# A selective state-space layer and an attention layer, each with routed experts

A Trainium2 kernel in raw Bass, and a series of changes to it. Each change is traced through the code, then its result is given.

The kernel gives each engine its own instruction stream and orders the streams only by named semaphores, some of which the pool engine seeds at the start. In the state-space part it walks eight blocks of 256 tokens, with sixteen steps `s` per block, each covering two states `n` of one channel half `h`. Per step the scalar engine writes exponentials to `abar`, the tensor engine writes `DW` and, once per two steps, the broadcast rows `CB_` into PSUM banks, the vector engine scans and multiplies into `zb`, the pool engine adds the two states, and `y_sum` accumulates the result in PSUM. Within block `b` the engines also prepare block `b + 1` (`pro_x`, `pro1` to `pro3`, `pro_a` to `pro_c`, `pro_m`, `pro_bd`) and project block `b - 1` through `down` and `down_a`, alternating between two buffers by `par`. Expert layers and the attention part follow, with the second set of experts run over 48 slots of 128 rows.

## The inputs

The reference program's inputs, by name, type and shape:

~~~text
L0_attn_X: float32 [8, 256, 128]
L0_attn_ln_g: float32 [128]
L0_attn_ln_b: float32 [128]
L0_attn_W_up1: float32 [256, 128]
L0_attn_conv_w: float32 [256, 1, 4]
L0_attn_conv_b: float32 [256]
L0_attn_W_ll: float32 [288, 256]
L0_attn_b_ll: float32 [288]
L0_attn_A_log: float32 [256, 16]
L0_attn_W_up2: float32 [256, 128]
L0_attn_W_down: float32 [128, 256]
L0_attn_b_down: float32 [128]
L0_ffn_Wr: float32 [128, 8]
L0_ffn_W1: float32 [8, 128, 512]
L0_ffn_b1: float32 [8, 512]
L0_ffn_W2: float32 [8, 512, 128]
L0_ffn_b2: float32 [8, 128]
L1_attn_Wq: float32 [8, 16, 16]
L1_attn_Wk: float32 [8, 16, 16]
L1_attn_Wv: float32 [8, 16, 16]
L1_attn_W1: float32 [128, 128]
L1_attn_W2: float32 [128, 128]
L1_attn_gn_w: float32 [128]
L1_attn_gn_b: float32 [128]
L1_ffn_Wr: float32 [128, 16]
L1_ffn_br: float32 [16]
L1_ffn_W1: float32 [16, 128, 512]
L1_ffn_b1: float32 [16, 512]
L1_ffn_W2: float32 [16, 512, 128]
L1_ffn_b2: float32 [16, 128]
~~~

## The kernel

This version passes the check below. Parts that the changes do not touch are left out, as marked.

~~~python
from contextlib import ExitStack
import concourse.bass as bass
from concourse import mybir
F32 = mybir.dt.float32
BF16 = mybir.dt.bfloat16
I32 = mybir.dt.int32
U32 = mybir.dt.uint32
ALU = mybir.AluOpType
ACT = mybir.ActivationFunctionType
AX = mybir.AxisListType
P = 128
NB, L = 8, 256
T = NB * L
NT = T // P
CH = 512
NC = T // CH
DI, N, K = 256, 16, 4
NH2 = DI // P
LP = L + K
HID = 512
HC = HID // P
E0, KTOP = 8, (T * 2) // 8
E1 = 16
SLOTT = 48
SLOTS = SLOTT * P
LAG = 3
HEADS, HD = 8, 16
SC = 384
EPS = 1e-5
PB = HID + P
NBITS = 30
class Chain:
    def __init__(self, eng, sem):
        self.eng, self.sem, self.n, self.calls = eng, sem, 0, 0
    def __call__(self, ins):
        ins.then_inc(self.sem, 1)
        self.n = self.n + 1
        self.calls += 1
        self.eng.wait_ge(self.sem, self.n)
    def loop(self, i, per):
        self.start, self.per, self.calls = self.n, per, 0
        self.n = self.start + i * per
    def end(self, count):
        assert self.calls == self.per, self.calls
        self.n = self.start + count * self.per
def layer_pair(nc, x, cf, mask_d, bits_i, bits_f, cols, conv_t, w_up1, w_up2, w_ll, a_log, a_log_t, w_down,
               wr0, w1_0, w2_0, b2_0, wq, wk, wv, wg, wo, wr1, br1, w1_1, w2_1, b_1, out):
    ctx = ExitStack()
    with ctx:
        def sb(name, shape, dt=F32):
            return ctx.enter_context(nc.sbuf_tensor(name, shape, dt))
        def sem(name):
            return ctx.enter_context(nc.semaphore(name))
        bank = [ctx.enter_context(nc.psum_tensor(f"bank{i}", [P, 512], F32)) for i in range(8)]
# ... lines 55 to 91 left out
        NCOL = cols.shape[1]
# ... lines 93 to 152 left out
        xd = nc.dram_tensor("slots_in", [SLOTS, P], F32, kind="Internal").ap()
        yd = nc.dram_tensor("slots_out", [SLOTS, P], F32, kind="Internal").ap()
# ... lines 155 to 173 left out
        S = {n: sem(n) for n in names}
        block = ctx.enter_context(nc.Block())
        FFN = {0: dict(E=E0, e0=0, func=ACT.Gelu, col=C_B10), 1: dict(E=E1, e0=E0, func=ACT.Relu, col=C_B11)}
# ... lines 177 to 192 left out
        def slot_steps(eng, stages):
            def step(t, u):
                for lag, f in stages:
                    k = t - lag
                    if not isinstance(k, int) or 0 <= k < SLOTT:
                        f(k, (u - lag) % 4)
# ... lines 199 to 203 left out
            for t in range(SLOTT, SLOTT + 4):
                step(t, t % 4)
        def later(k, n):
            return not isinstance(k, int) or k >= n
        dve_at = {}
        @block.vector
        def _(dve):
            link = Chain(dve, S["dve_link"])
            V = nc.vector
            def bc(ap, n):
                return ap[:, :, None].broadcast_to([P, NT, n])
# ... lines 215 to 248 left out
            dve_at["inva"] = link.n
            with dve.Fori(0, NC) as j:
                link.loop(j, 5 * NH2)
                for h in range(NH2):
                    d = delta[:, h, bass.ts(j, CH)]
                    dve.wait_ge(S["abs_r"], j * 2 + (2 + h + 1))
                    link(V.tensor_scalar(d, bank[h][:, :], colv[:, C_BD + h:C_BD + h + 1], 0.0, ALU.add, ALU.max))
                    dve.wait_ge(S["exp_r"], j * 2 + h + 1)
                    link(V.tensor_scalar(hbuf[:, h, 3, :], hbuf[:, h, 1, :], 1.0, None, ALU.add))
                    link(V.scalar_tensor_tensor(out=hbuf[:, h, 3, :], in0=hbuf[:, h, 3, :], scalar=-1.0, in1=hbuf[:, h, 1, :],
                                                op0=ALU.add, op1=ALU.subtract))
                    link(V.tensor_tensor(d, d, hbuf[:, h, 3, :], ALU.subtract))
                    dve.wait_ge(S["ln_r"], j * 2 + h + 1)
                    link(V.tensor_tensor(d, d, hbuf[:, h, 2, :], ALU.add))
                    dve.sem_inc(S["psd_free"], 1)
                    dve.sem_inc(S["w_r"], 1)
            link.end(NC)
            dve_at["delta"] = link.n
            dve.wait_ge(S["psd_free"], 4 + 4 * NC)
            dve.sem_inc(S["xm_ready"], 1)
            def mult(b, s):
                n2, h = s // 2, s % 2
                dve.wait_ge(S["cbc_ready"], b * 8 + n2 + 1)
                dve.wait_ge(S["ab_free"], b * 16 + (s + 9))
                for r in range(2):
                    n = 2 * n2 + r
                    m = V.scalar_tensor_tensor(out=zb[:, s % 8, r, :], in0=zb[:, s % 8, r, :], scalar=inva[:, h, n:n + 1],
                                               in1=bank[4][:, r * L:(r + 1) * L], op0=ALU.mult, op1=ALU.mult)
                m.then_inc(S["p_ready"], 1)
            def main(b, par):
                for s in range(16):
                    h = s % 2
                    dve.wait_ge(S["ab_ready"], b * 16 + s + 1)
                    dve.wait_ge(S["dw_ready"], b * 16 + s + 1)
                    dve.wait_ge(S["p_free"], b * 16 + s + 1)
                    for r in range(2):
                        m = V.tensor_tensor_scan(zb[:, s % 8, r, :], bank[s % 4][:, r * L:(r + 1) * L], abar[:, s % 8, r, :],
                                                 0.0, ALU.add, ALU.mult)
                    m.then_inc(S["ab_free"], 1)
                    if s >= 1:
                        mult(b, s - 1)
                mult(b, 15)
                dve.wait_ge(S["m_evac"], b + 1)
                if not (isinstance(b, int) and b < 2):
                    dve.wait_ge(S["dn_ready"], b - 1)
                link(V.tensor_tensor(yg[:, par, :, :], xcur[:, par, :, :], mcur[:, par, :, :], ALU.mult))
                dve.wait_ge(S["p_free"], b * 16 + (16 + 8))
                yf = yg[:, par, :, :].rearrange("p h l -> p (h l)")
                link(V.tensor_tensor(yf, bank[5][:, :], yf, ALU.subtract))
                dve.sem_inc(S["y_free"], 1)
                V.tensor_tensor(yg[:, par, :, :], yg[:, par, :, :], gate[:, :, bass.ds(b * L, L)], ALU.mult).then_inc(S["yg_ready"], 1)
            main(0, 0)
            with dve.Fori(0, 3) as i:
                link.loop(i, 4)
                main(i * 2 + 1, 1)
                main(i * 2 + 2, 0)
            link.end(3)
            main(7, 1)
            dve.wait_ge(S["p_free"], 8 * 16 + 8)
            dve.sem_inc(S["dve_done"], 1)
            for q in range(4):
                dve.wait_ge(S["pe_done"], q + 1)
                t = acc[:, 4 * q:4 * q + 4, :].rearrange("p t d -> p (t d)")
                V.tensor_tensor(t, t, bank[q % 2][:, :], ALU.add).then_inc(S["dve_done"], 1)
            def softmax(E, ready, at, nth):
                s = sc[:, :, 0:E]
                dve.wait_ge(S["pe_done"], ready)
                ps = at[:, 0:NT * E].rearrange("p (t e) -> p t e", t=NT)
                link(V.tensor_reduce(sm[:, 0, :], ps, AX.X, ALU.max))
                link(V.tensor_tensor(s, ps, bc(sm[:, 0, :], E), ALU.subtract))
                dve_at[nth] = link.n
                dve.wait_ge(S["exp_r"], 2 * NC + (1 if E == E0 else 2))
# ... lines 321 to 325 left out
            def per_e(ap):
                return ap[:, None, :].broadcast_to([P, NT, E0])
            tot = bank[3][:, 0:P].rearrange("p (t e) -> p t e", t=NT)
            link(V.memset(thr[:, :], 0))
            with dve.Fori(0, NBITS) as i:
                link.loop(i, 5)
                link(V.tensor_tensor(cand[:, :], thr[:, :], bis[:, bass.ds(i, 1), :].rearrange("p a e -> p (a e)"), ALU.bitwise_or))
                link(V.tensor_tensor(cmpb[:, :, :], s0, per_e(cand[:, :].bitcast(F32)), ALU.is_ge))
                dve.sem_inc(S["cnt_in"], 1)
# ... lines 335 to 366 left out
            dve.sem_inc(S["dve_done"], 1)
            def bias_rows(first):
                for q in range(4):
                    dve.wait_ge(S["pe_done"], first + q + 1)
                    t = acc[:, 4 * q:4 * q + 4, :].rearrange("p t d -> p (t d)")
                    V.tensor_tensor(t, t, bank[6 + q % 2][:, :], ALU.add).then_inc(S["dve_done"], 1)
# ... lines 373 to 440 left out
            G = NT * HEADS
            g0, g1, g2 = (hbuf[:, 1, k, 0:G] for k in range(3))
            def gb(ap):
                return ap[:, :, None].broadcast_to([P, G, HD])
# ... lines 445 to 468 left out
            def h_out(k, u):
                dve.wait_ge(S["hT_ps"], k + 1)
                if later(k, 2):
                    dve.wait_ge(S["y_ps"], k - 1)
                V.tensor_copy(hT[:, u % 2, :], bank[2 + u % 2][:, :]).then_inc(S["hT_sb"], 1)
            def y_out(k, u):
                dve.wait_ge(S["y_ps"], k + 1)
                if later(k, 4):
                    dve.wait_ge(S[f"y_st{u}"], (k - u) * 4)
                V.tensor_copy(ys[:, u, :], bank[6 + u % 2][:, 0:P]).then_inc(S["y_sb"], 1)
# ... lines 479 to 488 left out
        def _(sp):
            xv = x.rearrange("(t p) d -> p t d", p=P)
            for q in range(4):
                sp.dma_start(acc[:, 4 * q:4 * q + 4, :], xv[:, 4 * q:4 * q + 4, :]).then_inc(S["ld_x"], 16)
            for dst, src in ((ident[:, :], cf[:, 0:P]), (colv[:, :], cols), (cfs[:, :], cf[:, P:P + 401 + SLOTT]),
                             (abar[:, 0:4, :, :].rearrange("p a b l -> p (a b l)"), cf[:, P + 401 + SLOTT:])):
                sp.dma_start(dst, src).then_inc(S["ld_c"], 16)
            for k in range(K):
                sp.dma_start(convb[:, k, :], conv_t[k, :].partition_broadcast(P)).then_inc(S["ld_w"], 16)
            for dst, src in ((wup1, w_up1), (wup2, w_up2),
                             (wll[:, :, :], w_ll.rearrange("(h p) e -> p h e", p=P)),
                             (wdn[:, :, :], w_down.rearrange("(h p) e -> p h e", p=P)),
                             (nega[:, :, :], a_log.rearrange("(h p) n -> p h n", p=P)),
                             (invat[:, :], a_log_t), (wr0s[:, :], wr0), (b2s0[:, :], b2_0),
                             (bis[:, :, :], bits_i), (bfs[:, :, :], bits_f)):
                sp.dma_start(dst, src).then_inc(S["ld_w"], 16)
            with sp.Fori(0, E0 // 2) as i:
                for par in range(2):
                    e = i * 2 + par
                    sp.wait_ge(S["d_ready"], e * NC + 1)
                    sp.dma_start(w1b[:, par, :], w1_0[bass.ds(e, 1), :, :].rearrange("a p h -> p (a h)")).then_inc(S[f"w_ready{par}"], 16)
                    sp.dma_start(w2b[:, par, :, :].rearrange("p c d -> p (c d)"),
                                 w2_0[bass.ds(e, 1), :, :].rearrange("a p h -> p (a h)")).then_inc(S[f"w_ready{par}"], 16)
            sp.wait_ge(S["dve_done"], 7)
            for dst, src in ((maskd, mask_d), (wqs, wq), (wks, wk), (wvs, wv), (wgs, wg), (wos, wo),
                             (wr1s, wr1), (br1s, br1)):
                sp.dma_start(dst, src).then_inc(S["ld_late"], 16)
            for q in range(4):
                e = slice(4 * q, 4 * q + 4)
                sp.dma_start(w1r[:, e, :], w1_1.rearrange("e p h -> p e h")[:, e, :]).then_inc(S["ld_w1"], 16)
                sp.dma_start(w2r[:, e, :, :].rearrange("p e c d -> p e (c d)"),
                             w2_1.rearrange("e p h -> p e h")[:, e, :]).then_inc(S["ld_w1"], 16)
            sp.wait_ge(S["layer0"], 1)
            sp.dma_start(bias1, b_1).then_inc(S["ld_b"], 16)
            sp.wait_ge(S["b_split"], 1)
            sp.wait_ge(S["dve_done"], 17)
            for part, src in enumerate((bhi, bmid, blo)):
                sp.dma_start(b1p[part:part + 1, :, :], src[:, 0:HID]).then_inc(S["ld_bp"], 16)
                sp.dma_start(b2p[part:part + 1, :, :], src[:, HID:PB]).then_inc(S["ld_bp"], 16)
            sp.wait_ge(S["scattered"], 33 * 16)
            def load(k, u):
                if not isinstance(k, int):
                    sp.wait_ge(S["xT_ps"], k - 3)
                sp.dma_start(xs[:, u, :], xd[bass.ds(k * P, P), :]).then_inc(S[f"xs_in{u}"], 16)
            for u in range(4):
                load(u, u)
            with sp.Fori(0, SLOTT // 4 - 1) as i:
                for u in range(4):
                    load(i * 4 + (4 + u), u)
            for q in range(4):
                sp.wait_ge(S["combined"], 4 * q + 4)
                sp.dma_start(out.rearrange("(t p) d -> p t d", p=P)[:, 4 * q:4 * q + 4, :], acc[:, 4 * q:4 * q + 4, :]
                             ).then_inc(S["st_out"], 16)
            sp.wait_ge(S["st_out"], 64)
# ... lines 543 to 554 left out
                def down(k):
                    g = (i * 2 + f["e0"]) * NC + k
                    par = k // NC
                    pe.wait_ge(S["h_ready"], g * HC + 2 * HC)
                    pe.wait_ge(S["f_acc"], g + 1)
                    for tt in range(4):
                        for c in range(HC):
                            m = pe.matmul(bank[4 + k % 2][:, tt * P:(tt + 1) * P], hbuf[:, k % 2, c, tt * P:(tt + 1) * P],
                                          w2b[:, par, c, :], start=(c == 0), stop=(c == HC - 1))
                    m.then_inc(S["d_ready"], 1)
# ... lines 565 to 582 left out
        def _(pe):
            pe.wait_ge(S["ld_c"], 64)
            def transpose_norm(ready, free):
                for q in range(4):
                    pe.wait_ge(*ready)
                    if free(q):
                        pe.wait_ge(S["ps_free"], free(q))
                    for r in range(4):
                        m = pe.transpose(bank[q % 2][:, r * P:(r + 1) * P], src(4 * q + r), ident[:, :])
                    m.then_inc(S["ps_ready"], 1)
# ... lines 593 to 599 left out
            pe.wait_ge(S["ps_free"], 8)
            with pe.Fori(0, NC) as j:
                for q in range(4):
                    pe.wait_ge(S["psd_free"], j * 4 + q + 1)
                    h = q % 2
                    if q < 2:
                        for k in range(K):
                            m = pe.matmul(bank[q][:, :], wconv[:, k, h * P:(h + 1) * P],
                                          z2p[:, bass.ds(j * 2, 2), k:k + L], start=(k == 0), stop=(k == K - 1))
                    else:
                        m = pe.matmul(bank[q][:, :], wup2[:, h * P:(h + 1) * P],
                                      z2p[:, bass.ds(j * 2, 2), K - 1:K - 1 + L], start=True, stop=True)
                    m.then_inc(S["psd_ready"], 1)
            pe.wait_ge(S["psd_free"], 4 * NC + 4)
            with pe.Fori(0, NC) as j:
                for h in range(NH2):
                    pe.wait_ge(S["psd_free"], j * 2 + (4 * NC + 4 + h - 1))
                    for kh in range(NH2):
                        m = pe.matmul(bank[h][:, :], wll[:, kh, h * P:(h + 1) * P], xm[:, kh, bass.ts(j, CH)],
                                      start=(kh == 0), stop=(kh == NH2 - 1))
                    m.then_inc(S["psd_ready"], 1)
            pe.wait_ge(S["psd_free"], 4 * NC + 4 + 2 * NC)
            DW, CB_, Y, M0, M1 = bank[0:4], bank[4], bank[5], bank[6], bank[7]
            def pro1(b, par):
                pe.wait_ge(S["xcur_ready"], b + 1)
                if not (isinstance(b, int) and b == 0):
                    pe.wait_ge(S["m_evac"], b)
                    pe.wait_ge(S["pro_bte"], b)
                    pe.wait_ge(S["dn_evac"], b - 1) if not (isinstance(b, int) and b == 1) else None
                for c in range(2):
                    for h in range(NH2):
                        pe.transpose(M0[:, c * DI + h * P:c * DI + (h + 1) * P], xcur[:, par, h, c * P:(c + 1) * P], ident[:, :])
                for w in range(2):
                    for h in range(NH2):
                        m = pe.matmul(M1[0:N, w * L:(w + 1) * L], wll[:, h, DI + w * N:DI + (w + 1) * N],
                                      xcur[:, par, h, :], start=(h == 0), stop=(h == NH2 - 1))
                m.then_inc(S["pro_x"], 1)
            def pro2(b, par):
                pe.wait_ge(S["pro_xe"], b + 1)
                pe.sem_inc(S["pe_past"], 1)
                for c in range(2):
                    m = pe.transpose(M0[:, c * N:(c + 1) * N], bcur[:, par, c * P:(c + 1) * P], ident[0:N, 0:N])
                m.then_inc(S["pro_bt"], 1)
            def pro3(b, par):
                pe.wait_ge(S["cb_ready"], b + 1)
                for h in range(NH2):
                    m = pe.matmul(M1[:, h * L:(h + 1) * L], invat[:, h * P:(h + 1) * P], cb[:, par, :], start=True, stop=True)
                m.then_inc(S["m_ready"], 1)
            def down(b, par, last):
                pe.wait_ge(S["yg_ready"], b + 1)
                pe.wait_ge(S["pro_bte"], 8 if last else b + 3)
                for h in range(NH2):
                    m = pe.matmul(M0[:, 0:L], wdn[:, h, :], yg[:, par, h, :], start=(h == 0), stop=(h == NH2 - 1))
                m.then_inc(S["dn_ready"], 1)
            def y_sum(b, s):
                n2, h = s // 2, s % 2
                pe.wait_ge(S["q_ready"], b * 16 + s + 1)
                if s == 0:
                    pe.wait_ge(S["y_free"], b + 1)
                pe.matmul(Y[:, h * L:(h + 1) * L], ident[:, :], zb[:, s % 8, 0, :], start=(s == 0), stop=(s == 15),
                          skip_group_check=True).then_inc(S["p_free"], 1)
            def c_rows(b, par, n2):
                pe.wait_ge(S["p_ready"], b * 16 + 2 * n2 + 2)
                for r in range(2):
                    m = pe.matmul(CB_[:, r * L:(r + 1) * L], selb[:, 2 * n2 + r, :], csp[:, par, :], start=True, stop=True)
                m.then_inc(S["cbc_ready"], 1)
            def main(b, par, more):
                first = isinstance(b, int) and b == 0
                pe.wait_ge(S["csp_lo"], b + 1)
                for s in range(16):
                    n2, h = s // 2, s % 2
                    if h == 0:
                        pe.wait_ge(S["bd_ready"], b * 8 + n2 + 1)
                    pe.wait_ge(S["ab_free"], b * 16 + s + 5)
                    o = DW[s % 4][:, :].rearrange("p (n t) -> p n t", n=2)
                    pe.matmul(o[:, :, 0:P + 1], xT[:, par, 0, h * P:(h + 1) * P], bd[:, par, 0, 2 * n2:2 * n2 + 2, :],
                              start=True, stop=False, skip_group_check=True)
                    pe.matmul(o[:, :, P:L], xT[:, par, 1, h * P:(h + 1) * P], bd[:, par, 1, 2 * n2:2 * n2 + 2, 0:P],
                              start=False, stop=True, skip_group_check=True).then_inc(S["dw_ready"], 1)
                    if h == 0 and s:
                        c_rows(b, par, s // 2 - 1)
                    if s >= 4:
                        y_sum(b, s - 4)
                    if more:
                        if s == 1:
                            pro1(b + 1, 1 - par)
                        if s == 4:
                            pro2(b + 1, 1 - par)
                        if s == 8:
                            pro3(b + 1, 1 - par)
                    if s == 6 and not first:
                        down(b - 1, 1 - par, not more)
                c_rows(b, par, 7)
                y_sum(b, 12)
                y_sum(b, 13)
                y_sum(b, 14)
                y_sum(b, 15)
            pe.wait_ge(S["pool_done"], 1)
            pe.wait_ge(S["act_done"], 2)
            pro1(0, 0)
            pro2(0, 0)
            pro3(0, 0)
            main(0, 0, True)
            with pe.Fori(0, 3) as i:
                main(i * 2 + 1, 1, True)
                main(i * 2 + 2, 0, True)
            main(7, 1, False)
            pe.wait_ge(S["dn_evac"], 8)
            pe.wait_ge(S["yg_ready"], 8)
            for h in range(NH2):
                m = pe.matmul(M0[:, 0:L], wdn[:, h, :], yg[:, 1, h, :], start=(h == 0), stop=(h == NH2 - 1))
            m.then_inc(S["dn_ready"], 1)
            pe.wait_ge(S["dn_evac"], 9)
            ymt = z2p[:, :, :].rearrange("p b l -> p (b l)")
            for q in range(4):
                pe.wait_ge(S["dve_done"], 3 if q < 2 else 2 + q)
                for r in range(4):
                    t = 4 * q + r
                    m = pe.transpose(bank[q % 2][:, r * P:(r + 1) * P], ymt[:, t * P:(t + 1) * P], ident[:, :])
                m.then_inc(S["pe_done"], 1)
            pe.wait_ge(S["dve_done"], 7)
            for t in range(NT):
                m = pe.matmul(bank[2][:, t * E0:(t + 1) * E0], xnT[:, t * P:(t + 1) * P], wr0s[:, :], start=True, stop=True)
            m.then_inc(S["pe_done"], 1)
            with pe.Fori(0, NBITS + 1) as i:
                pe.wait_ge(S["cnt_in"], i + 1)
                pe.matmul(bank[3][:, 0:P], onesb[:, :], cmpb[:, :, :], start=True, stop=True).then_inc(S["cnt_out"], 1)
# ... lines 727 to 730 left out
            def bias_rows(E, b2, done):
                for q in range(4):
                    if q:
                        pe.wait_ge(S["act_done"], done + q)
                    for r in range(4):
                        t = 4 * q + r
                        m = pe.transpose(bank[6][0:E, r * P:(r + 1) * P], gt[:, 0:E, t], ident[:, :])
                    m.then_inc(S["pe_done"], 1)
                pe.wait_ge(S["act_done"], done + 4)
# ... lines 740 to 767 left out
            def project(b, par):
                if not (isinstance(b, int) and b == 0):
                    pe.wait_ge(S["qk_sb"], b)
                pe.sem_inc(S["pe_past"], 1)
                for g in range(2):
                    for w, o in ((wqs, 0), (wks, L)):
                        m = pe.matmul(bank[4 + g][:, o:o + L], w[:, g, :], xnT[:, bass.ds(b * L, L)], start=True, stop=True)
                m.then_inc(S["qk_ps"], 1)
            def scores(b, par, h):
                g, hh = h // 4, h % 4
                o = slice(32 * hh, 32 * hh + 32)
                if h == 0:
                    pe.wait_ge(S["qk_sb"], b + 1)
                pe.wait_ge(S["pm_ready"], b * 8 + (h + 1))
                pe.matmul(bank[hh][:, 0:L], qk[o, par, g, 1, 0:P], qk[o, par, g, 0, :], start=True, stop=True)
                pe.matmul(bank[hh][:, L:SC], qk[o, par, g, 1, P:L], qk[o, par, g, 0, P:L], start=True, stop=True
                          ).then_inc(S["s_ready"], 1)
# ... lines 785 to 797 left out
            def attend(b, par, more):
                for h in range(HEADS):
                    scores(b, par, h)
                    if h >= 3:
                        retain(b, par, h - 3)
                    elif not (isinstance(b, int) and b == 0):
                        retain(b - 1, 1 - par, h + 5)
                    if h == 4 and more:
                        project(b + 1, 1 - par)
# ... lines 807 to 831 left out
            def expert(k):
                return pe.value_load(eidx[0:1, bass.ds(k, 1)], min_val=0, max_val=E1 - 1)
            def turn_x(k, u):
                pe.wait_ge(S[f"xs_in{u}"], (k - u) * 4 + 16)
                if later(k, 2):
                    pe.wait_ge(S["xT_sb"], k - 1)
                pe.transpose(bank[4 + u % 2][:, 0:P], xs[:, u, :], ident[:, :]).then_inc(S["xT_ps"], 1)
            def up(k, u):
                e = expert(k)
# ... lines 841 to 848 left out
            def turn_h(k, u):
                pe.wait_ge(S["h_sb"], k + 1)
                if later(k, 2):
                    pe.wait_ge(S["hT_sb"], k - 1)
                for c in range(HC):
                    m = pe.transpose(bank[2 + u % 2][:, c * P:(c + 1) * P], hs[:, u % 2, c * P:(c + 1) * P], ident[:, :])
                m.then_inc(S["hT_ps"], 1)
            def down(k, u):
                e = expert(k)
                if later(k, 2):
                    pe.wait_ge(S["y_sb"], k - 1)
                pe.sem_inc(S["pe_past"], 1)
                pe.matmul(bank[6 + u % 2][:, 0:P], onesb[0:3, :], b2p[:, bass.ds(e, 1), :], start=True, stop=False)
                pe.wait_ge(S["hT_sb"], k + 1)
                pe.sem_inc(S["pe_past"], 1)
                for c in range(HC):
                    m = pe.matmul(bank[6 + u % 2][:, 0:P], hT[:, u % 2, c * P:(c + 1) * P], w2r[:, bass.ds(e, 1), c, :],
                                  start=False, stop=(c == HC - 1))
                m.then_inc(S["y_ps"], 1)
            slot_steps(pe, ((0, turn_x), (1, up), (2, turn_h), (LAG, down)))
        @block.scalar
        def _(act):
# ... lines 871 to 882 left out
            def norm_sqrt(k):
                act.wait_ge(S["dve_link"], dve_at[k])
                nc.scalar.activation(st[:, 3, :], st[:, 2, :], ACT.Sqrt).then_inc(S["abs_r"], 1)
            norm_sqrt(0)
            norm_sqrt(1)
            with act.Fori(0, NC) as j:
                for q in range(4):
                    h = q % 2
                    act.wait_ge(S["psd_ready"], j * 4 + q + 1)
                    act.sem_inc(S["act_past"], 1)
                    if q < 2:
                        nc.scalar.activation(xm[:, h, bass.ts(j, CH)], bank[q][:, :], ACT.Silu,
                                             bias=colv[:, C_CB + h:C_CB + h + 1]).then_inc(S["psd_free"], 1)
                    else:
                        nc.scalar.activation(gate[:, h, bass.ts(j, CH)], bank[q][:, :], ACT.Silu).then_inc(S["psd_free"], 1)
            sp_t = hbuf
            with act.Fori(0, NC) as j:
                for h in range(NH2):
                    act.wait_ge(S["psd_ready"], j * 2 + (4 * NC + h + 1))
                    act.wait_ge(S["w_r"], j * 2 + h + 1)
                    nc.scalar.activation(sp_t[:, h, 0, :], bank[h][:, :], ACT.Abs, bias=colv[:, C_BD + h:C_BD + h + 1]
                                         ).then_inc(S["abs_r"], 1)
                    act.wait_ge(S["abs_r"], j * 2 + (2 + h + 1))
                    nc.scalar.activation(sp_t[:, h, 1, :], sp_t[:, h, 0, :], ACT.Exp, scale=-1.0).then_inc(S["exp_r"], 1)
                    act.wait_ge(S["exp_r"], j * 2 + h + 1)
                    nc.scalar.activation(sp_t[:, h, 2, :], sp_t[:, h, 1, :], ACT.Ln, bias=1.0).then_inc(S["ln_r"], 1)
            def pro_a(b, par):
                act.wait_ge(S["pro_x"], b + 1)
                if not (isinstance(b, int) and b < 2):
                    act.wait_ge(S["dw_ready"], b * 16 - 16)
                    act.wait_ge(S["cb_ready"], b - 1)
                nc.scalar.activation(xT[:, par, :, :].rearrange("p c d -> p (c d)"), bank[6][:, :], ACT.Copy).then_inc(S["ee"], 1)
                nc.scalar.activation(bcur[:, par, :], bank[7][0:N, 0:L], ACT.Identity, bias=colv[0:N, C_BB:C_BB + 1]
                                     ).then_inc(S["ee"], 1)
                nc.scalar.activation(ccur[:, par, :], bank[7][0:N, L:2 * L], ACT.Identity, bias=colv[0:N, C_BC:C_BC + 1]
                                     ).then_inc(S["ee"], 1)
                act.wait_ge(S["ee"], b * 3 + 3)
                nc.scalar.activation(csp[0:N, par, :], ccur[:, par, :], ACT.Copy).then_inc(S["pro_xe"], 1)
                act.wait_ge(S["pro_xe"], b + 1)
                act.sem_inc(S["csp_hi"], 1)
            def pro_b(b, par):
                act.wait_ge(S["pro_bt"], b + 1)
                if not (isinstance(b, int) and b < 2):
                    act.wait_ge(S["bd_ready"], b * 8 - 8)
                nc.scalar.activation(btok[:, par, :, :].rearrange("p c n -> p (c n)"), bank[6][:, 0:2 * N], ACT.Copy
                                     ).then_inc(S["pro_bte"], 1)
                act.wait_ge(S["csp_r"], b + 1)
                nc.scalar.activation(csp[32:32 + N, par, :], cres[:, 0, :], ACT.Copy).then_inc(S["csp_mid"], 1)
                act.wait_ge(S["csp_r2"], b + 1)
                nc.scalar.activation(csp[64:64 + N, par, :], cres[:, 1, :], ACT.Copy).then_inc(S["csp_lo"], 1)
            def pro_c(b, par):
                act.wait_ge(S["m_ready"], b + 1)
                if not (isinstance(b, int) and b < 2):
                    act.wait_ge(S["yg_ready"], b - 1)
                nc.scalar.activation(mcur[:, par, :, :].rearrange("p h l -> p (h l)"), bank[7][:, :], ACT.Copy
                                     ).then_inc(S["m_evac"], 1)
            ymt = z2p[:, :, :].rearrange("p b l -> p (b l)")
            def down_a(b, par):
                act.wait_ge(S["dn_ready"], b + 1)
                act.sem_inc(S["act_past"], 1)
                nc.scalar.activation(ymt[:, bass.ds(b * L, L)], bank[6][:, 0:L], ACT.Identity,
                                     bias=colv[:, C_DN:C_DN + 1]).then_inc(S["dn_evac"], 1)
            def main(b, par, more):
                for s in range(16):
                    n2, h = s // 2, s % 2
                    act.wait_ge(S["ab_free"], b * 16 + s + 1)
                    act.sem_inc(S["act_past"], 1)
                    for r in range(2):
                        n = 2 * n2 + r
                        m = nc.scalar.activation(abar[:, s % 8, r, :], delta[:, h, bass.ds(b * L, L)], ACT.Exp,
                                                 scale=negs[:, h, n:n + 1])
                    m.then_inc(S["ab_ready"], 1)
                    if s == 10 and not (isinstance(b, int) and b == 0):
                        down_a(b - 1, 1 - par)
                    if more:
                        if s == 4:
                            pro_a(b + 1, 1 - par)
                        if s == 9:
                            pro_b(b + 1, 1 - par)
                        if s == 12:
                            pro_c(b + 1, 1 - par)
            negs = nega
# ... lines 965 to 969 left out
            act.wait_ge(S["dve_link"], dve_at["delta"])
            main(0, 0, True)
            with act.Fori(0, 3) as i:
                main(i * 2 + 1, 1, True)
                main(i * 2 + 2, 0, True)
            main(7, 1, False)
            down_a(7, 1)
            act.wait_ge(S["dve_link"], dve_at["smax0"])
            nc.scalar.activation(sc[:, :, 0:E0], sc[:, :, 0:E0], ACT.Exp).then_inc(S["exp_r"], 1)
            def gate_rows(E, first):
                for q in range(4):
                    act.wait_ge(S["pe_done"], first + q + 1)
                    nc.scalar.activation(gtT[0:E, 4 * q:4 * q + 4, :].rearrange("e t p -> e (t p)"), bank[6][0:E, :], ACT.Copy
                                         ).then_inc(S["act_done"], 1)
# ... lines 984 to 992 left out
            def qk_out(b, par):
                act.wait_ge(S["qk_ps"], b + 1)
                if not (isinstance(b, int) and b < 2):
                    act.wait_ge(S["pm_free"], b * 8)
                for g in range(2):
                    m = nc.scalar.activation(qk[:, par, g, :, :].rearrange("p w l -> p (w l)"), bank[4 + g][:, :], ACT.Copy)
                m.then_inc(S["qk_sb"], 1)
            def ret_out(b, par):
                act.wait_ge(S["pm_free"], b * 8 + 16)
                act.sem_inc(S["act_past"], 1)
                nc.scalar.activation(ret[:, bass.ds(b * 2, 2), :], bank[6 + par][:, 0:2 * P].rearrange("p (t d) -> p t d", t=2),
                                     ACT.Copy).then_inc(S["r_free"], 1)
            qk_out(0, 0)
            qk_out(1, 1)
            with act.Fori(0, 3) as i:
                ret_out(i * 2, 0)
                qk_out(i * 2 + 2, 0)
# ... lines 1010 to 1018 left out
            def x_out(k, u):
                act.wait_ge(S["xT_ps"], k + 1)
                if later(k, 2):
                    act.wait_ge(S["h_ps"], k - 1)
                nc.scalar.activation(xsT[:, u % 2, :], bank[4 + u % 2][:, 0:P], ACT.Copy).then_inc(S["xT_sb"], 1)
            def relu(k, u):
                act.wait_ge(S["h_ps"], k + 1)
                if later(k, 2):
                    act.wait_ge(S["hT_ps"], k - 1)
                nc.scalar.activation(hs[:, u % 2, :], bank[u % 2][:, :], ACT.Relu).then_inc(S["h_sb"], 1)
            def store(k, u):
                act.wait_ge(S["y_sb"], k + 1)
                act.dma_start(yd[bass.ds(k * P, P), :], ys[:, u, :]).then_inc(S[f"y_st{u}"], 16)
            slot_steps(act, ((0, x_out), (1, relu), (4, store)))
        @block.gpsimd
        def _(pool):
            link = Chain(pool, S["pool_link"])
            for name, n in (("psd_free", 4), ("ab_free", 8), ("p_ready", 2), ("y_free", 1), ("p_free", 8), ("dn_evac", 1),
                            ("h_ready", HC), ("d_ready", 5), ("pm_free", 8), ("f_acc", 2), ("w_r", 2), ("pm_ready", 4),
                            ("r_free", 2)):
                pool.sem_inc(S[name], n)
            link(nc.gpsimd.memset(z2p[:, :, 0:K - 1], 0.0))
            link(nc.gpsimd.memset(csp[:, :, :], 0.0))
            link(nc.gpsimd.memset(bd[:, 0, 0, 0, 0:P], 0.0))
            nc.gpsimd.dma_start(xd.rearrange("(p k) d -> p k d", p=P), bd[:, 0, 0, 0, None, 0:P].broadcast_to([P, SLOTT, P])
                                ).then_inc(S["scattered"], 16)
            pool.wait_ge(S["ld_w"], 14 * 16)
            for k in range(K):
                m = nc.gpsimd.tensor_tensor(wconv[:, k, :], wup1, convb[:, k, :], ALU.mult)
            m.then_inc(S["wconv_ready"], 1)
            pool.wait_ge(S["dve_link"], dve_at["inva"])
            pool.sem_inc(S["pool_done"], 1)
            pool.wait_ge(S["xm_ready"], 1)
            pool.wait_ge(S["scattered"], 16)
            def pro_x(b, par):
                if not (isinstance(b, int) and b < 2):
                    pool.wait_ge(S["yg_ready"], b - 1)
                    pool.wait_ge(S["pro_x"], b - 1)
                pool.sem_inc(S["pool_past"], 1)
                nc.gpsimd.tensor_copy(xcur[:, par, :, :], xm[:, :, bass.ds(b * L, L)]).then_inc(S["xcur_ready"], 1)
            def pro_c(b, par):
                pool.wait_ge(S["csp_hi"], b + 1)
                if not (isinstance(b, int) and b == 0):
                    pool.wait_ge(S["csp_lo"], b)
                nc.gpsimd.tensor_tensor(cres[:, 0, :], ccur[:, par, :], csp[0:N, par, :], ALU.subtract).then_inc(S["csp_r"], 1)
                if not (isinstance(b, int) and b == 0):
                    pool.wait_ge(S["m_ready"], b)
                nc.gpsimd.tensor_tensor(cb[:, par, :], ccur[:, par, :], bcur[:, par, :], ALU.mult).then_inc(S["cb_ready"], 1)
            def pro_m(b, par):
                pool.wait_ge(S["csp_mid"], b + 1)
                pool.sem_inc(S["pool_past"], 1)
                nc.gpsimd.tensor_copy(cmid[:, :], cres[:, 0, :]).then_inc(S["pool_link"], 1)
                pool.wait_ge(S["pool_link"], b + link.n + 1)
                nc.gpsimd.tensor_tensor(cres[:, 1, :], cres[:, 0, :], cmid[:, :], ALU.subtract).then_inc(S["csp_r2"], 1)
            def pro_bd(b, par, n2):
                if n2 == 0:
                    pool.wait_ge(S["pro_bte"], b + 1)
                    if not (isinstance(b, int) and b < 2):
                        pool.wait_ge(S["dw_ready"], b * 16 - 16)
                n = slice(2 * n2, 2 * n2 + 2)
                for c in range(2):
                    m = nc.gpsimd.tensor_tensor(bd[:, par, c, n, :], bid[:, None, :].broadcast_to([P, 2, P + 1]),
                                                btok[:, par, c, n, None].broadcast_to([P, 2, P + 1]), ALU.mult)
                m.then_inc(S["bd_ready"], 1)
            def main(b, par, more):
                if more:
                    pro_x(b + 1, 1 - par)
                for s in range(16):
                    pool.wait_ge(S["p_ready"], b * 16 + s + 3)
                    nc.gpsimd.tensor_tensor(zb[:, s % 8, 0, :], zb[:, s % 8, 0, :], zb[:, s % 8, 1, :], ALU.add
                                            ).then_inc(S["q_ready"], 1)
                    if more:
                        if s == 3:
                            pro_c(b + 1, 1 - par)
                        if s == 5:
                            pro_m(b + 1, 1 - par)
                        if s >= 8:
                            pro_bd(b + 1, 1 - par, s - 8)
            pro_x(0, 0)
            pro_c(0, 0)
            pro_m(0, 0)
            for n2 in range(8):
                pro_bd(0, 0, n2)
            main(0, 0, True)
            with pool.Fori(0, 3) as i:
                main(i * 2 + 1, 1, True)
                main(i * 2 + 2, 0, True)
            main(7, 1, False)
            pool.wait_ge(S["ld_b"], 16)
            pool.wait_ge(S["dve_done"], 16)
            link.n = link.n + NB
            link(nc.gpsimd.tensor_copy(bhi, bias1))
            link(nc.gpsimd.tensor_tensor(bres, bias1, bhi, ALU.subtract))
            link(nc.gpsimd.tensor_copy(bmid, bres))
            link(nc.gpsimd.tensor_tensor(bres, bres, bmid, ALU.subtract))
            link(nc.gpsimd.tensor_copy(blo, bres))
            pool.sem_inc(S["b_split"], 1)
            pool.wait_ge(S["scattered"], 16)
            for t in range(NT):
                for w in range(2):
                    nc.gpsimd.indirect_dma_start(
                        out=xd, out_offset=bass.IndirectOffsetOnAxis(ap=slot[:, w, t:t + 1], axis=0),
                        in_=xn[:, t, :], in_offset=None).then_inc(S["scattered"], 16)
            for u in range(4):
                pool.wait_ge(S[f"y_st{u}"], SLOTT // 4 * 16)
            for t in range(NT):
                for w in range(2):
                    nc.gpsimd.indirect_dma_start(
                        out=ygath[:, w, t, :], out_offset=None, in_=yd,
                        in_offset=bass.IndirectOffsetOnAxis(ap=slot[:, w, t:t + 1], axis=0)
                        ).then_inc(S[f"gath{t}"], 16)
def kernel(**inputs):
    import numpy as np
    import concourse.bacc as bacc
    from concourse.bass_utils import run_bass_kernel_spmd as run
    a = {k: np.asarray(v) for k, v in inputs.items()}
    f = np.float32
# ... lines 1136 to 1143 left out
    cf = np.concatenate([ident, bid, np.ones((P, P), f), np.triu(np.ones((P, P), f), 1),
                         np.tile(np.arange(E1, dtype=f), (P, 1)),
                         np.tile(np.arange(SLOTT, dtype=f), (P, 1)), sel.reshape(P, -1)], axis=1)
# ... lines 1147 to 1150 left out
    bits = np.tile((1 << np.arange(NBITS - 1, -1, -1))[None, :, None], (P, 1, E0))
# ... lines 1152 to 1164 left out
    def padded(w):
        o = np.zeros((P, 2, 4, 32), f)
        for h in range(HEADS):
            o[h * HD:(h + 1) * HD, h // 4, h % 4, 0:HD] = w[h]
        return o.reshape(P, 2, P)
# ... lines 1170 to 1184 left out
    ins = {k: nc.dram_tensor(f"in_{k}", v.shape, mybir.dt.from_np(v.dtype), kind="ExternalInput").ap()
           for k, v in arrays.items()}
    out = nc.dram_tensor("out_x", [T, P], F32, kind="ExternalOutput").ap()
# ... lines 1188 to 1191 left out
~~~

## The check

Each version is built for the chip and then run in the instruction-level simulator with its race detector on. The run must end, and the outputs must be finite and agree with the reference within bounds. A version can fail by a data race (a PSUM bank conflict among them), a semaphore race, a deadlock, NaN or inf, wrong values, a read of memory that it has not written, or a refusal by the build. The simulator fills memory that was never written with NaN and refuses most reads of bytes that still belong to an earlier tile.

## Change 1, to the kernel above

~~~diff
--- before.py
+++ after.py
@@ -1033,7 +1033,7 @@
         @block.gpsimd
         def _(pool):
             link = Chain(pool, S["pool_link"])
-            for name, n in (("psd_free", 4), ("ab_free", 8), ("p_ready", 2), ("y_free", 1), ("p_free", 8), ("dn_evac", 1),
+            for name, n in (("psd_free", 4), ("ab_free", 8), ("p_ready", 2), ("y_free", 1), ("p_free", 8), ("dn_evac", 1), ("dn_ready", 1),
                             ("h_ready", HC), ("d_ready", 5), ("pm_free", 8), ("f_acc", 2), ("w_r", 2), ("pm_ready", 4),
                             ("r_free", 2)):
                 pool.sem_inc(S[name], n)
@@ -1052,7 +1052,6 @@
             pool.wait_ge(S["scattered"], 16)
             def pro_x(b, par):
                 if not (isinstance(b, int) and b < 2):
-                    pool.wait_ge(S["yg_ready"], b - 1)
                     pool.wait_ge(S["pro_x"], b - 1)
                 pool.sem_inc(S["pool_past"], 1)
                 nc.gpsimd.tensor_copy(xcur[:, par, :, :], xm[:, :, bass.ds(b * L, L)]).then_inc(S["xcur_ready"], 1)
~~~

The change gives `dn_ready` an initial count of one and removes the `yg_ready` wait from `pro_x` on the pool engine. Two things are to be checked: whether `down_a` still reads `bank[6]` only after the matmuls of its own block's `down`, and whether `pro_x` overwrites `xcur[:, par]` only after the vector engine has read it for `yg`.

`down(b)` adds one to `dn_ready`, and `down_a(b)` waits for `b + 1`. With a seed of one, `down_a(0)` passes without any matmul of `down(0)` and can read `bank[6]` while it is being written. That is a fault, but `down_a(0)` sits at `s == 10` of the scalar engine's `main(1)`, behind `pro_b(2, 0)`, which waits for `pro_bt >= 3`. `pro2(2, 0)` supplies that count behind `pro1(2, 0)`, which waits for `xcur_ready >= 3`, the count of `pro_x(2, 0)`. That copy therefore comes first.

`pro_x(2, 0)` opens the pool engine's `main(1)` and overwrites `xcur[:, 0]`. The vector engine reads those bytes for block 0 in `link(V.tensor_tensor(yg[:, par, :, :], xcur[:, par, :, :], mcur[:, par, :, :], ALU.mult))`, right after `mult(0, 15)`.

The remaining wait, `pro_x >= 1`, covers only the tensor engine's `pro1(0, 0)`. The pool engine's latest count from the vector engine is `p_ready >= 18`, raised by `mult(0, 15)`, one instruction before the read. The copy can replace block 0's data under the read: a data race.

Verdict: it fails with a data race.

Result: the version failed with a data race.

~~~text
RaceCondition: Single-core race (core 0)
WRITE(hbuf) without proper synchronization with prior op READ(hbuf) which is DVE instruction #134, but this WRITE is only synchronized with DVE instructions through #133.
Prior Instruction I-345 : DVE TensorTensor wait:S[m_evac]>=1 out=[dt.float32@xn_set+1024:[[2048, 128], [1, 512]]] in=[dt.float32@hbuf_set:[[4096, 128], [1, 512]], dt.float32@hbuf_set+1024:[[4096, 128], [1, 512]]] op=AluOpType.mult  update:S[dve_link]++1
Current Instruction I-5757 :  PL TensorCopy out=[dt.float32@hbuf_set:[[4096, 128], [1, 512]]] in=[dt.float32@xm_set:R[Pool_tmp_5764][[4096, 128], [2048, 2], [1, 256]]]  update:S[xcur_ready]++1
~~~

## Change 2, to the kernel above

~~~diff
--- before.py
+++ after.py
@@ -275,9 +275,18 @@
                     m = V.scalar_tensor_tensor(out=zb[:, s % 8, r, :], in0=zb[:, s % 8, r, :], scalar=inva[:, h, n:n + 1],
                                                in1=bank[4][:, r * L:(r + 1) * L], op0=ALU.mult, op1=ALU.mult)
                 m.then_inc(S["p_ready"], 1)
+            def finish(b, par):
+                dve.wait_ge(S["m_evac"], b + 1)
+                if later(b, 2):
+                    dve.wait_ge(S["dn_ready"], b - 1)
+                link(V.tensor_tensor(yg[:, par, :, :], xm[:, :, bass.ds(b * L, L)], mcur[:, par, :, :], ALU.mult))
+                dve.wait_ge(S["p_free"], b * 16 + (16 + 8))
+                yf = yg[:, par, :, :].rearrange("p h l -> p (h l)")
+                link(V.tensor_tensor(yf, bank[5][:, :], yf, ALU.subtract))
+                dve.sem_inc(S["y_free"], 1)
+                V.tensor_tensor(yg[:, par, :, :], yg[:, par, :, :], gate[:, :, bass.ds(b * L, L)], ALU.mult).then_inc(S["yg_ready"], 1)
             def main(b, par):
                 for s in range(16):
-                    h = s % 2
                     dve.wait_ge(S["ab_ready"], b * 16 + s + 1)
                     dve.wait_ge(S["dw_ready"], b * 16 + s + 1)
                     dve.wait_ge(S["p_free"], b * 16 + s + 1)
@@ -287,16 +296,10 @@
                     m.then_inc(S["ab_free"], 1)
                     if s >= 1:
                         mult(b, s - 1)
-                mult(b, 15)
-                dve.wait_ge(S["m_evac"], b + 1)
-                if not (isinstance(b, int) and b < 2):
-                    dve.wait_ge(S["dn_ready"], b - 1)
-                link(V.tensor_tensor(yg[:, par, :, :], xcur[:, par, :, :], mcur[:, par, :, :], ALU.mult))
-                dve.wait_ge(S["p_free"], b * 16 + (16 + 8))
-                yf = yg[:, par, :, :].rearrange("p h l -> p (h l)")
-                link(V.tensor_tensor(yf, bank[5][:, :], yf, ALU.subtract))
-                dve.sem_inc(S["y_free"], 1)
-                V.tensor_tensor(yg[:, par, :, :], yg[:, par, :, :], gate[:, :, bass.ds(b * L, L)], ALU.mult).then_inc(S["yg_ready"], 1)
+                    elif later(b, 1):
+                        mult(b - 1, 15)
+                    if s == 6 and later(b, 1):
+                        finish(b - 1, 1 - par)
             main(0, 0)
             with dve.Fori(0, 3) as i:
                 link.loop(i, 4)
@@ -304,7 +307,8 @@
                 main(i * 2 + 2, 0)
             link.end(3)
             main(7, 1)
-            dve.wait_ge(S["p_free"], 8 * 16 + 8)
+            mult(7, 15)
+            finish(7, 1)
             dve.sem_inc(S["dve_done"], 1)
             for q in range(4):
                 dve.wait_ge(S["pe_done"], q + 1)
@@ -677,9 +681,13 @@
                     pe.matmul(o[:, :, P:L], xT[:, par, 1, h * P:(h + 1) * P], bd[:, par, 1, 2 * n2:2 * n2 + 2, 0:P],
                               start=False, stop=True, skip_group_check=True).then_inc(S["dw_ready"], 1)
                     if h == 0 and s:
-                        c_rows(b, par, s // 2 - 1)
+                        c_rows(b, par, n2 - 1)
+                    elif h == 0 and not first:
+                        c_rows(b - 1, 1 - par, 7)
                     if s >= 4:
                         y_sum(b, s - 4)
+                    elif not first:
+                        y_sum(b - 1, s + 12)
                     if more:
                         if s == 1:
                             pro1(b + 1, 1 - par)
@@ -687,13 +695,8 @@
                             pro2(b + 1, 1 - par)
                         if s == 8:
                             pro3(b + 1, 1 - par)
-                    if s == 6 and not first:
+                    if s == 10 and not first:
                         down(b - 1, 1 - par, not more)
-                c_rows(b, par, 7)
-                y_sum(b, 12)
-                y_sum(b, 13)
-                y_sum(b, 14)
-                y_sum(b, 15)
             pe.wait_ge(S["pool_done"], 1)
             pe.wait_ge(S["act_done"], 2)
             pro1(0, 0)
@@ -704,6 +707,9 @@
                 main(i * 2 + 1, 1, True)
                 main(i * 2 + 2, 0, True)
             main(7, 1, False)
+            c_rows(7, 1, 7)
+            for s in range(12, 16):
+                y_sum(7, s)
             pe.wait_ge(S["dn_evac"], 8)
             pe.wait_ge(S["yg_ready"], 8)
             for h in range(NH2):
@@ -911,6 +917,7 @@
                 if not (isinstance(b, int) and b < 2):
                     act.wait_ge(S["dw_ready"], b * 16 - 16)
                     act.wait_ge(S["cb_ready"], b - 1)
+                    act.wait_ge(S["cbc_ready"], b * 8 - 8)
                 nc.scalar.activation(xT[:, par, :, :].rearrange("p c d -> p (c d)"), bank[6][:, :], ACT.Copy).then_inc(S["ee"], 1)
                 nc.scalar.activation(bcur[:, par, :], bank[7][0:N, 0:L], ACT.Identity, bias=colv[0:N, C_BB:C_BB + 1]
                                      ).then_inc(S["ee"], 1)
@@ -952,7 +959,7 @@
                         m = nc.scalar.activation(abar[:, s % 8, r, :], delta[:, h, bass.ds(b * L, L)], ACT.Exp,
                                                  scale=negs[:, h, n:n + 1])
                     m.then_inc(S["ab_ready"], 1)
-                    if s == 10 and not (isinstance(b, int) and b == 0):
+                    if s == 13 and not (isinstance(b, int) and b == 0):
                         down_a(b - 1, 1 - par)
                     if more:
                         if s == 4:
@@ -1052,7 +1059,6 @@
             pool.wait_ge(S["scattered"], 16)
             def pro_x(b, par):
                 if not (isinstance(b, int) and b < 2):
-                    pool.wait_ge(S["yg_ready"], b - 1)
                     pool.wait_ge(S["pro_x"], b - 1)
                 pool.sem_inc(S["pool_past"], 1)
                 nc.gpsimd.tensor_copy(xcur[:, par, :, :], xm[:, :, bass.ds(b * L, L)]).then_inc(S["xcur_ready"], 1)
@@ -1092,17 +1098,22 @@
                             pro_c(b + 1, 1 - par)
                         if s == 5:
                             pro_m(b + 1, 1 - par)
-                        if s >= 8:
-                            pro_bd(b + 1, 1 - par, s - 8)
+                        if s >= 7 and s % 2:
+                            pro_bd(b + 1, 1 - par, (s - 7) // 2)
+                    if s in (1, 3, 5):
+                        pro_bd(b, par, 5 + s // 2)
             pro_x(0, 0)
+            pro_x(1, 1)
             pro_c(0, 0)
             pro_m(0, 0)
-            for n2 in range(8):
+            for n2 in range(5):
                 pro_bd(0, 0, n2)
             main(0, 0, True)
-            with pool.Fori(0, 3) as i:
+            with pool.Fori(0, 2) as i:
                 main(i * 2 + 1, 1, True)
                 main(i * 2 + 2, 0, True)
+            main(5, 1, True)
+            main(6, 0, True)
             main(7, 1, False)
             pool.wait_ge(S["ld_b"], 16)
             pool.wait_ge(S["dve_done"], 16)
~~~

The change defers each block's last `mult`, `finish`, `c_rows` and `y_sum` calls into the next block, shifts `down`, `down_a` and `pro_bd`, and adds `pro_x(1, 1)` to the prologue. Two things are to be checked: whether `finish` at `s == 6` can supply the `y_free` count that `y_sum(b, 0)` awaits, and whether `xcur_ready` makes `pro1` read `xcur` only after its own block's `pro_x`.

`y_sum(1, 0)` runs at `s == 4` of the tensor engine's `main(1)` and waits for `y_free >= 2`. One count is the seed, and the second comes from `finish(0, 0)`, behind the vector engine's scan of `s == 6`, which needs `dw_ready >= 23`. Up to `y_sum(1, 0)` the tensor engine has supplied 16 + 5 = 21, and the scan of `s == 5` wants 22. That is a circle, but it lies in block 1.

Block 0 breaks before it. `pro_x(0, 0)` and the new `pro_x(1, 1)` bring `xcur_ready` to 2. The pool engine's `main(0, 0, True)` then opens with `pro_x(b + 1, 1 - par)`, a second `pro_x(1, 1)`.

At `s == 1` of the tensor engine's `main(0)`, `pro1(1, 1)` waits for `xcur_ready >= 2`, which the first copy satisfies. The latest pool work it has waited for is `bd_ready >= 1`, the first of five `pro_bd` calls ahead of the second copy. Its transposes race with that copy on `xcur[:, 1]`. These two copies carry equal bytes, but the count stays one ahead, so `pro1(2, 0)` can read block 0's rows before `pro_x(2, 0)`.

Verdict: it fails with a data race.

Result: the version failed with a data race.

~~~text
RaceCondition: Single-core race (core 0)
READ(hbuf) without proper synchronization with prior op WRITE(hbuf) which is Pool instruction #30, but this READ is only synchronized with Pool instructions through #21.
Prior Instruction I-5703 :  PL TensorCopy out=[dt.float32@hbuf_set+512:[[4096, 128], [1, 512]]] in=[dt.float32@xm_set+256:[[4096, 128], [2048, 2], [1, 256]]]  update:S[xcur_ready]++1
Current Instruction I-2099 :  PE Matmult wait:S[pro_bte]>=1 out=[dt.float32@bank6_set:[[512, 128], [1, 128]]] in=[dt.float32@ident_set:[[128, 128], [1, 128]], dt.float32@hbuf_set+512:[[4096, 128], [1, 128]]] start_tensor_calc=True stop_tensor_calc=True is_transpose=True tile_size=(128, 128) tile_position=(0, 0) 
~~~

## Change 3, to the kernel above

~~~diff
--- before.py
+++ after.py
@@ -273,7 +273,7 @@
                 for r in range(2):
                     n = 2 * n2 + r
                     m = V.scalar_tensor_tensor(out=zb[:, s % 8, r, :], in0=zb[:, s % 8, r, :], scalar=inva[:, h, n:n + 1],
-                                               in1=bank[4][:, r * L:(r + 1) * L], op0=ALU.mult, op1=ALU.mult)
+                                               in1=bank[2 + n2 % 2][:, r * L:(r + 1) * L], op0=ALU.mult, op1=ALU.mult)
                 m.then_inc(S["p_ready"], 1)
             def main(b, par):
                 for s in range(16):
@@ -282,7 +282,7 @@
                     dve.wait_ge(S["dw_ready"], b * 16 + s + 1)
                     dve.wait_ge(S["p_free"], b * 16 + s + 1)
                     for r in range(2):
-                        m = V.tensor_tensor_scan(zb[:, s % 8, r, :], bank[s % 4][:, r * L:(r + 1) * L], abar[:, s % 8, r, :],
+                        m = V.tensor_tensor_scan(zb[:, s % 8, r, :], bank[s % 2][:, r * L:(r + 1) * L], abar[:, s % 8, r, :],
                                                  0.0, ALU.add, ALU.mult)
                     m.then_inc(S["ab_free"], 1)
                     if s >= 1:
@@ -293,13 +293,13 @@
                     dve.wait_ge(S["dn_ready"], b - 1)
                 link(V.tensor_tensor(yg[:, par, :, :], xcur[:, par, :, :], mcur[:, par, :, :], ALU.mult))
                 dve.wait_ge(S["p_free"], b * 16 + (16 + 8))
-                yf = yg[:, par, :, :].rearrange("p h l -> p (h l)")
-                link(V.tensor_tensor(yf, bank[5][:, :], yf, ALU.subtract))
-                dve.sem_inc(S["y_free"], 1)
+                for h in range(NH2):
+                    link(V.tensor_tensor(yg[:, par, h, :], bank[4 + h][:, 0:L], yg[:, par, h, :], ALU.subtract))
+                    dve.sem_inc(S["y_free"], 1)
                 V.tensor_tensor(yg[:, par, :, :], yg[:, par, :, :], gate[:, :, bass.ds(b * L, L)], ALU.mult).then_inc(S["yg_ready"], 1)
             main(0, 0)
             with dve.Fori(0, 3) as i:
-                link.loop(i, 4)
+                link.loop(i, 6)
                 main(i * 2 + 1, 1)
                 main(i * 2 + 2, 0)
             link.end(3)
@@ -619,7 +619,7 @@
                                       start=(kh == 0), stop=(kh == NH2 - 1))
                     m.then_inc(S["psd_ready"], 1)
             pe.wait_ge(S["psd_free"], 4 * NC + 4 + 2 * NC)
-            DW, CB_, Y, M0, M1 = bank[0:4], bank[4], bank[5], bank[6], bank[7]
+            DW, CB_, Y, M0, M1 = bank[0:2], bank[2:4], bank[4:6], bank[6], bank[7]
             def pro1(b, par):
                 pe.wait_ge(S["xcur_ready"], b + 1)
                 if not (isinstance(b, int) and b == 0):
@@ -654,32 +654,31 @@
             def y_sum(b, s):
                 n2, h = s // 2, s % 2
                 pe.wait_ge(S["q_ready"], b * 16 + s + 1)
-                if s == 0:
-                    pe.wait_ge(S["y_free"], b + 1)
-                pe.matmul(Y[:, h * L:(h + 1) * L], ident[:, :], zb[:, s % 8, 0, :], start=(s == 0), stop=(s == 15),
-                          skip_group_check=True).then_inc(S["p_free"], 1)
-            def c_rows(b, par, n2):
-                pe.wait_ge(S["p_ready"], b * 16 + 2 * n2 + 2)
-                for r in range(2):
-                    m = pe.matmul(CB_[:, r * L:(r + 1) * L], selb[:, 2 * n2 + r, :], csp[:, par, :], start=True, stop=True)
-                m.then_inc(S["cbc_ready"], 1)
+                if n2 == 0:
+                    pe.wait_ge(S["y_free"], b * 2 + h + 1)
+                pe.matmul(Y[h][:, 0:L], ident[:, :], zb[:, s % 8, 0, :], start=(n2 == 0), stop=(n2 == 7)
+                          ).then_inc(S["p_free"], 1)
             def main(b, par, more):
                 first = isinstance(b, int) and b == 0
                 pe.wait_ge(S["csp_lo"], b + 1)
                 for s in range(16):
                     n2, h = s // 2, s % 2
                     if h == 0:
+                        pe.wait_ge(S["p_ready"], b * 16 + 2 * n2)
+                        for r in range(2):
+                            m = pe.matmul(CB_[n2 % 2][:, r * L:(r + 1) * L], selb[:, 2 * n2 + r, :], csp[:, par, :],
+                                          start=True, stop=True)
+                        m.then_inc(S["cbc_ready"], 1)
+                    if h == 0:
                         pe.wait_ge(S["bd_ready"], b * 8 + n2 + 1)
-                    pe.wait_ge(S["ab_free"], b * 16 + s + 5)
-                    o = DW[s % 4][:, :].rearrange("p (n t) -> p n t", n=2)
+                    pe.wait_ge(S["ab_free"], b * 16 + s + 7)
+                    o = DW[s % 2][:, :].rearrange("p (n t) -> p n t", n=2)
                     pe.matmul(o[:, :, 0:P + 1], xT[:, par, 0, h * P:(h + 1) * P], bd[:, par, 0, 2 * n2:2 * n2 + 2, :],
                               start=True, stop=False, skip_group_check=True)
                     pe.matmul(o[:, :, P:L], xT[:, par, 1, h * P:(h + 1) * P], bd[:, par, 1, 2 * n2:2 * n2 + 2, 0:P],
                               start=False, stop=True, skip_group_check=True).then_inc(S["dw_ready"], 1)
-                    if h == 0 and s:
-                        c_rows(b, par, s // 2 - 1)
-                    if s >= 4:
-                        y_sum(b, s - 4)
+                    if s >= 3:
+                        y_sum(b, s - 3)
                     if more:
                         if s == 1:
                             pro1(b + 1, 1 - par)
@@ -689,8 +688,6 @@
                             pro3(b + 1, 1 - par)
                     if s == 6 and not first:
                         down(b - 1, 1 - par, not more)
-                c_rows(b, par, 7)
-                y_sum(b, 12)
                 y_sum(b, 13)
                 y_sum(b, 14)
                 y_sum(b, 15)
@@ -1033,7 +1030,7 @@
         @block.gpsimd
         def _(pool):
             link = Chain(pool, S["pool_link"])
-            for name, n in (("psd_free", 4), ("ab_free", 8), ("p_ready", 2), ("y_free", 1), ("p_free", 8), ("dn_evac", 1),
+            for name, n in (("psd_free", 4), ("ab_free", 8), ("p_ready", 2), ("y_free", 2), ("p_free", 8), ("dn_evac", 1),
                             ("h_ready", HC), ("d_ready", 5), ("pm_free", 8), ("f_acc", 2), ("w_r", 2), ("pm_ready", 4),
                             ("r_free", 2)):
                 pool.sem_inc(S[name], n)
~~~

The change gives `DW`, `CB_` and `Y` two PSUM banks each, issues the `CB_` matmuls ahead of their `DW` pair, and counts `y_free` per half. Two things are to be checked: whether the `ab_free` and `p_ready` waits hold each `DW` and `CB_` bank until its last reader finishes, and whether `y_free` lets `y_sum` restart each `Y` bank only after its subtraction.

`ab_free` starts at 8 and gains one per scan pair, so `b * 16 + s + 7` demands `16b + s - 1` pairs: all through `s - 2`, the last reader of `bank[s % 2]`. `p_ready` starts at 2, so `b * 16 + 2 * n2` demands products through `2 * n2 - 3`, the second reader of the rows of `n2 - 2` in the same `CB_` bank. At `n2` 0 and 1 these are products 13 and 15 of the preceding block. The vector engine's step `s - 2` makes that scan and product `s - 3` from `DW` and rows already issued, so these waits and `y_sum(b, s - 3)` close no circle.

`p_free >= 16b + 24`, with its seed of 8, means all sixteen `y_sum` matmuls of the block are complete. The vector engine then subtracts from `bank[4]`, waits through `link`, raises `y_free`, and repeats for `bank[5]`. With a seed of 2, `b * 2 + h + 1` admits half `h` only after its subtraction in block `b - 1`. `start=(n2 == 0)` clears written bits in its own bank alone, by the zero-region rule of the Trainium skill's "PSUM — Partial Sum Buffer". Three links per `main` match `link.loop(i, 6)`.

Verdict: it passes the check.

Result: the version passed the check.

## Change 4, to the kernel above

~~~diff
--- before.py
+++ after.py
@@ -952,7 +952,7 @@
                         m = nc.scalar.activation(abar[:, s % 8, r, :], delta[:, h, bass.ds(b * L, L)], ACT.Exp,
                                                  scale=negs[:, h, n:n + 1])
                     m.then_inc(S["ab_ready"], 1)
-                    if s == 10 and not (isinstance(b, int) and b == 0):
+                    if s == 13 and not (isinstance(b, int) and b == 0):
                         down_a(b - 1, 1 - par)
                     if more:
                         if s == 4:
~~~

The change moves the scalar engine's call of `down_a(b - 1, 1 - par)` from `s == 10` to `s == 13`, after `pro_c(b + 1, 1 - par)`. Two things are to be checked: whether `bank[6]` keeps the result of `down` until `down_a` raises `dn_evac`, and whether `pro_c` can get its `m_ready` count without waiting on that later `dn_evac`.

In the tensor engine's `main(b)`, `down(b - 1)` at `s == 6` writes `bank[6]` after `pro_bte >= b + 2` (8 in `main(7)`), so the latest transposes of `pro2` are copied out. Through `b == 5` the next writer is `pro1(b + 2)`, which waits for `dn_evac >= b + 1`: the seed plus `b` evacuations, ending with `down_a(b - 1)`. After `down(5)` it is `down(6)`, whose `yg_ready >= 7` needs block 6's exponential of `s == 15`. That stands behind `down_a(5, 1)` in a queue which the Trainium skill's "PSUM — Partial Sum Buffer" calls strict FIFO. The final matmuls wait for `dn_evac >= 8`, which includes `down_a(6, 0)`. The result is kept.

`pro_c(b + 1)` waits for `m_ready >= b + 2`, raised by `pro3(b + 1)` at `s == 8`. Ahead of that, `pro1(b + 1)` asks for `dn_evac >= b`, whose evacuations belong to earlier blocks. `down(b - 1)` asks for the count that `pro_b` raised at `s == 9`, and `pro3` for the pool engine's `cb_ready`. None needs `down_a(b - 1)`, and its `dn_ready` count is issued before `pro3`, so the call at `s == 13` completes.

Verdict: it passes the check.

Result: the version passed the check.

## Change 5, on top of change 3

~~~diff
--- before.py
+++ after.py
@@ -1085,9 +1085,9 @@
                     nc.gpsimd.tensor_tensor(zb[:, s % 8, 0, :], zb[:, s % 8, 0, :], zb[:, s % 8, 1, :], ALU.add
                                             ).then_inc(S["q_ready"], 1)
                     if more:
-                        if s == 3:
+                        if s == 5:
                             pro_c(b + 1, 1 - par)
-                        if s == 5:
+                        if s == 7:
                             pro_m(b + 1, 1 - par)
                         if s >= 8:
                             pro_bd(b + 1, 1 - par, s - 8)
~~~

The change moves the pool engine's calls of `pro_c` and `pro_m` for the next block from `s == 3` and `s == 5` to `s == 5` and `s == 7`. Two things are to be checked: whether `csp_r` and `csp_r2` can arrive while the scalar engine waits in `pro_b` at `s == 9`, and whether `cb_ready` can arrive while the tensor engine waits in `pro3` at `s == 8`.

`pro_b(b + 1)` follows the exponential of `s == 9`, so `ab_ready` reaches `16b + 10` before the scalar engine waits there. It raises `pro_bte` before asking for `csp_r`, which releases the tensor engine from `down(b - 1)` at `s == 6`. The pool engine's add at `s == 5` needs `p_ready >= 16b + 8`, that is products through `mult(b, 5)`, made in the vector engine's step 6. `pro_c` then gives `csp_r`, and the scalar engine gives `csp_mid`. The add at `s == 7` needs `16b + 10`, so `mult(b, 7)` from step 8, whose scan wants `ab_ready >= 16b + 9`. One more than that is there, so `pro_m` can give `csp_r2`.

The tensor engine enters `pro3(b + 1)` after issuing `DW` of `s == 8` and the `CB_` rows through `n2 == 4`, so `dw_ready` reaches the `16b + 9` of step 8. Its own waits before that, `p_ready >= 16b + 8` and `q_ready >= 16b + 6`, are met by step 6 and the add at `s == 5`. `pro_c` needs besides `csp_hi` from `pro_a` at `s == 4`, and `csp_lo` and `m_ready` at `b + 1`, raised for block `b`. So `cb_ready` arrives.

Verdict: it passes the check.

Result: the version passed the check.
